# A change to a kernel

A Trainium2 kernel in Tile for eight cores. Each change is traced through the code before it is run; then its result is given, and at the end why.

## The inputs

From the reference program:

~~~python
kernel_name = 'mk_decoder_preln_d1_seqx_r2_2f8133'
~~~

The reference program's inputs, by name, type and shape, before any split over the cores:

~~~text
x: bfloat16 [32, 256, 512]
ctx_1024: bfloat16 [32, 256, 512]
L0_xattn_w_sim: bfloat16 [1536]
L0_xattn_b_sim: bfloat16 [1]
L0_xattn_W_qv: bfloat16 [2048, 512]
L0_xattn_b_qv: bfloat16 [512]
L0_ffn_W_r: bfloat16 [512, 512]
L0_ffn_W_k: bfloat16 [512, 512]
L0_ffn_W_v: bfloat16 [512, 512]
L0_ffn_mu_r: bfloat16 [512]
L0_ffn_mu_k: bfloat16 [512]
~~~

## The kernel

This version passes the check below.

~~~python
import math
import concourse.bass as bass
import concourse.tile as tile
from concourse import mybir
BF = mybir.dt.bfloat16
F32 = mybir.dt.float32
ALU = mybir.AluOpType
ACTF = mybir.ActivationFunctionType
AX = mybir.AxisListType
NB = 4
STAGGER = 10.0
P = 128
D = 512
H = 16
HD = 32
SC = 1.0 / math.sqrt(HD)
SHIFT = 45.0
SAFE = 1.015
ALL = ("core_a", "core_b", "hbm")
def input_shard_spec():
    return {"x": (ALL, None, None), "ctx_1024": (ALL, None, None)}
class Merge:
    def __init__(self):
        self.live, self.pe, self.done = [], 0.0, {}
    def add(self, key, gen, at=0.0, after=()):
        self.live.append([key, gen, at, tuple(after)])
    def run(self):
        while self.live:
            ready = [s for s in self.live if all(k in self.done for k in s[3])]
            s = min(ready, key=lambda t: max([t[2]] + [self.done[k] for k in t[3]]))
            t = max([s[2]] + [self.done[k] for k in s[3]])
            try:
                length, pe = next(s[1])
            except StopIteration:
                self.done[s[0]] = t
                self.live.remove(s)
                continue
            if pe:
                start = max(t, self.pe - length + pe)
                self.pe = max(t, self.pe) + pe
                t = start
            s[2] = t + length
def kernel(tc, ins, outs):
    nc = tc.nc
    x, ctx = ins["x"], ins["ctx_1024"]
    out = outs[0]
    groups = [list(range(8))]
    with (
        tc.tile_pool(name="const", bufs=1) as cp,
        tc.tile_pool(name="work", bufs=2) as wp,
        tc.tile_pool(name="small", bufs=4) as sp,
        tc.tile_pool(name="psS", bufs=3, space=bass.MemoryType.PSUM) as psS,
        tc.tile_pool(name="psM", bufs=4, space=bass.MemoryType.PSUM) as psM,
        tc.tile_pool(name="psW", bufs=1, space=bass.MemoryType.PSUM) as psW,
    ):
        xin = [cp.tile([P, 2, D], BF, name=f"xin{b}") for b in range(NB)]
        cin = [cp.tile([P, 2, D], BF, name=f"cin{b}") for b in range(NB)]
        for b in range(NB):
            nc.sync.dma_start(out=xin[b][:], in_=x[b].rearrange("(i p) d -> p i d", p=P))
        rows = cp.tile([20, P], BF, name="rows")
        nc.scalar.dma_start(out=rows[0:12, :], in_=ins["L0_xattn_w_sim"][:].rearrange("(r p) -> r p", p=P))
        nc.scalar.dma_start(out=rows[12:16, :], in_=ins["L0_ffn_mu_r"][:].rearrange("(r p) -> r p", p=P))
        nc.scalar.dma_start(out=rows[16:20, :], in_=ins["L0_ffn_mu_k"][:].rearrange("(r p) -> r p", p=P))
        bq = cp.tile([1, D], BF, name="bq")
        nc.scalar.dma_start(out=bq[:], in_=ins["L0_xattn_b_qv"][:].rearrange("(r p) -> r p", r=1))
        bs = cp.tile([1, 1], BF, name="bs")
        nc.scalar.dma_start(out=bs[:], in_=ins["L0_xattn_b_sim"][:].rearrange("(r p) -> r p", r=1))
        for b in range(NB):
            nc.sync.dma_start(out=cin[b][:], in_=ctx[b].rearrange("(i p) d -> p i d", p=P))
        wnat = {}
        for w in ("r", "k", "v"):
            wnat[w] = wp.tile([P, 4, D], BF, name="x1b", bufs=3)
            nc.sync.dma_start(out=wnat[w][:], in_=ins[f"L0_ffn_W_{w}"].rearrange("(k p) n -> p k n", p=P))
        wq = cp.tile([P, 16, D], BF, name="wq")
        wqv = ins["L0_xattn_W_qv"].rearrange("(k p) n -> p k n", p=P)
        for s in range(4):
            nc.sync.dma_start(out=wq[:, 4 * s : 4 * s + 4, :], in_=wqv[:, 4 * s : 4 * s + 4, :])
        ident = cp.tile([P, P], BF, name="ident")
        identf = cp.tile([P, P], F32, name="identf")
        nc.vector.memset(ident[:], 1.0)
        nc.gpsimd.affine_select(out=ident[:], in_=ident[:], pattern=[[1, P]], compare_op=ALU.is_equal, fill=0.0, base=0, channel_multiplier=-1)
        nc.vector.tensor_copy(out=identf[:], in_=ident[:])
        nhalf = cp.tile([P, 2], F32, name="nhalf")
        nc.vector.memset(nhalf[:], -0.5)
        onesr = cp.tile([1, P], BF, name="onesr")
        nc.vector.memset(onesr[:], 1.0)
        onec = cp.tile([P, 1], F32, name="onec")
        nc.vector.memset(onec[:], 1.0)
        mT = cp.tile([P, NB, 256], BF, name="mT")
        nc.vector.memset(mT[:], -SHIFT / SC)
        v1 = [cp.tile([P, 2, H, HD + 1], BF, name=f"v1_{b}") for b in range(NB)]
        for b in range(NB):
            nc.vector.memset(v1[b][:, :, :, HD : HD + 1], 1.0)
        selc = cp.tile([P, 32], F32, name="selc")
        nc.vector.tensor_reduce(out=selc[:], in_=ident[:].rearrange("p (j q) -> p q j", j=4), axis=AX.X, op=ALU.add)
        sel = cp.tile([P, 4, P], BF, name="sel")
        nc.vector.tensor_copy(out=sel[:], in_=selc[:, 0:4].unsqueeze(2).to_broadcast([P, 4, P]))
        negmask = cp.tile([P, 2, 256], F32, name="negmask")
        nc.gpsimd.memset(negmask[:], 0.0)
        nc.gpsimd.affine_select(out=negmask[:], in_=negmask[:], pattern=[[128, 2], [-1, 256]], compare_op=ALU.is_ge, fill=-1e30, base=0, channel_multiplier=1)
        cols = cp.tile([P, 20], F32, name="cols")
        colb = cp.tile([P, 20], BF, name="colb")
        pt = psM.tile([P, 4, 256], BF, name="pm")
        nc.tensor.transpose(pt[:, 0, 0:20], rows[:], ident[0:20, 0:20])
        nc.vector.tensor_copy(out=cols[:], in_=pt[:, 0, 0:20])
        nc.vector.tensor_copy(out=colb[:], in_=pt[:, 0, 0:20])
        bqb = cp.tile([P, D], F32, name="bqb")
        pm = psM.tile([P, 512], F32, name="pm")
        nc.tensor.matmul(pm[:], lhsT=onesr[:], rhs=bq[:], start=True, stop=True)
        nc.scalar.copy(out=bqb[:], in_=pm[:])
        def copy(eng, dst, src):
            if eng == "act":
                nc.scalar.copy(out=dst, in_=src)
            else:
                nc.vector.tensor_copy(out=dst, in_=src)
        def transpose8(dst, src, eng=("act", "act"), whole=False):
            pt = psM.tile([P, 4, 256], BF, name="pm")
            for i in range(2):
                for c in range(4):
                    nc.tensor.transpose(pt[:, c, i * P : (i + 1) * P], src(i, c), ident[:])
                if not whole:
                    copy(eng[i], dst[:, :, i * P : (i + 1) * P], pt[:, :, i * P : (i + 1) * P])
            if whole:
                copy(eng[0], dst, pt[:])
        def ln_rstd(var, rs):
            nc.gpsimd.tensor_scalar(out=rs, in0=var, scalar1=1e-5, scalar2=None, op0=ALU.add)
            nc.gpsimd.tensor_tensor(out=rs, in0=rs, in1=nhalf[:, 0 : rs.shape[1]], op=ALU.pow)
        def ln_apply(src, dst, mv, rs, i):
            nc.vector.tensor_scalar(out=dst, in0=src, scalar1=mv[:, i, 0:1], scalar2=rs[:, i : i + 1], op0=ALU.subtract, op1=ALU.mult)
        def layernorm(src, dst):
            mv = sp.tile([P, 2, 2], F32, name="mv", bufs=6)
            rs = sp.tile([P, 2], F32, name="rs", bufs=6)
            for i in range(2):
                st = sp.tile([P, 6], F32, name="st")
                nc.vector.bn_stats(out=st[:], in_=src[:, i, :])
                nc.vector.bn_aggr(out=mv[:, i, :], in_=st[:])
            ln_rstd(mv[:, :, 1], rs[:])
            for i in range(2):
                ln_apply(src[:, i, :], dst[:, i, :], mv, rs, i)
        xT = [cp.tile([P, 4, 256], BF, name=f"xT{b}") for b in range(NB)]
        mv1 = cp.tile([P, NB, 2, 2], F32, name="mv1")
        rs1 = cp.tile([P, NB, 2], F32, name="rs1")
        for b in range(NB):
            for i in range(2):
                st = sp.tile([P, 6], F32, name="st")
                nc.vector.bn_stats(out=st[:], in_=xin[b][:, i, :])
                nc.vector.bn_aggr(out=mv1[:, b, i, :], in_=st[:])
            ln_rstd(mv1[:, b, :, 1], rs1[:, b])
        r2 = cp.tile([P, 2 * NB], F32, name="r2")
        rsf = rs1[:].rearrange("p b i -> p (b i)")
        nc.vector.tensor_tensor(out=r2[:], in0=rsf, in1=rsf, op=ALU.mult)
        nc.vector.tensor_tensor(out=r2[:], in0=r2[:], in1=mv1[:].rearrange("p b i s -> p (b i) s")[:, :, 1], op=ALU.mult)
        nc.vector.tensor_scalar(out=r2[:], in0=r2[:], scalar1=SAFE, scalar2=None, op0=ALU.is_le)
        ch = psM.tile([P, 512], F32, name="pm")
        nc.tensor.matmul(ch[0:1, 0 : 2 * NB], lhsT=onec[:], rhs=r2[:], start=True, stop=True)
        flag = cp.tile([1, 1], mybir.dt.int32, name="flag")
        fsum = cp.tile([1, 1], F32, name="fsum")
        nc.vector.tensor_reduce(out=fsum[:], in_=ch[0:1, 0 : 2 * NB], axis=AX.X, op=ALU.add)
        nc.vector.tensor_copy(out=flag[:], in_=fsum[:])
        nsafe = nc.values_load(flag[0:1, 0:1], engines=[mybir.EngineType.PE, mybir.EngineType.DVE], min_val=0, max_val=2 * NB * P)
        xn = [wp.tile([P, 2, D], BF, name="xn", bufs=NB) for b in range(NB)]
        for b in range(NB):
            for i in range(2):
                ln_apply(xin[b][:, i, :], xn[b][:, i, :], mv1[:, b], rs1[:, b], i)
            transpose8(xT[b][:], lambda i, c: xn[b][:, i, c * P : (c + 1) * P], eng=("act", "dve"), whole=False)
        def values(b):
            for i in range(2):
                nc.gpsimd.tensor_copy(out=v1[b][:, i, :, 0:HD], in_=xn[b][:, i, :].rearrange("p (h e) -> p h e", h=H))
        values(0)
        ctxT = [cp.tile([P, 4, 256], BF, name=f"ctxT{b}") for b in range(NB)]
        def ctx_transpose(b):
            transpose8(ctxT[b][:], lambda i, c: cin[b][:, i, c * P : (c + 1) * P], eng=("dve", "dve"), whole=True)
        with tc.If(nsafe < 2 * NB * P):
            for b in range(NB):
                mq = sp.tile([P, 2, 4, 32], F32, name="mq", bufs=1)
                nc.vector.memset(mq[:], 0.0)
                for hp in range(8):
                    c, j0 = hp // 2, 2 * (hp % 2)
                    sm = wp.tile([P, 2, 2, 256], F32, name="sm", bufs=1)
                    for jj in range(2):
                        j = j0 + jj
                        ps = psS.tile([P, 2, 256], F32, name="ps")
                        xs = xT[b][32 * j : 32 * j + 32, c, :]
                        for i in range(2):
                            nc.tensor.matmul(ps[:, i, :], lhsT=xs[:, i * P : (i + 1) * P], rhs=xs, start=True, stop=True)
                        nc.vector.tensor_tensor(out=sm[:, jj], in0=ps[:], in1=negmask[:], op=ALU.add)
                    nc.vector.tensor_reduce(out=mq[:, :, j0 : j0 + 2, c].rearrange("p i j -> p j i"), in_=sm[:], axis=AX.X, op=ALU.max)
                for i in range(2):
                    pm = psM.tile([P, 512], F32, name="pm")
                    nc.tensor.transpose(pm[:, 0:128], mq[:, i].rearrange("p a b -> p (a b)"), identf[:])
                    nc.vector.tensor_scalar(out=mT[:, b, i * 128 : (i + 1) * 128], in0=pm[:, 0:128], scalar1=-1.0, scalar2=None, op0=ALU.mult)
        wT = {w: cp.tile([P, 4, D], BF, name=f"wT_{w}") for w in ("r", "k", "v")}
        def weights():
            for b in range(1, NB):
                values(b)
            for b in range(2):
                ctx_transpose(b)
                yield 1.0, 0.6
            for w in ("k", "r", "v"):
                for hf in range(2):
                    pt = psM.tile([P, 4, 256], BF, name="pm")
                    for c in range(4):
                        for i in range(2):
                            nc.tensor.transpose(pt[:, c, i * P : (i + 1) * P], wnat[w][:, 2 * hf + i, c * P : (c + 1) * P], ident[:])
                    dst = wT[w][:, :, hf * 256 : hf * 256 + 256]
                    if w == "v":
                        nc.vector.tensor_scalar(out=dst, in0=pt[:], scalar1=0.5, scalar2=None, op0=ALU.mult)
                    else:
                        nc.vector.tensor_copy(out=dst, in_=pt[:])
                    yield 1.0, 0.6
            for b in range(2, NB):
                ctx_transpose(b)
                yield 1.0, 0.6
        gat = [nc.dram_tensor(f"gat{b}", [8, P, 2 * D], BF) for b in range(NB - 1)]
        gl = [cp.tile([P, 8, D], BF, name=f"gl{i}") for i in range(2)]
        x1bs, x2s = {}, {}
        def attention(b):
            at = wp.tile([P, 2, H, HD], BF, name="at", bufs=1)
            pend = []
            def finish_pair():
                o, hp, pT = pend.pop(0)
                for jj in range(2):
                    h = 2 * hp + jj
                    for i, kk, kt in ((0, 0, 0), (1, 1, 0), (1, 2, 1)):
                        nc.tensor.matmul(o[:, i, h % 4, :], lhsT=pT[jj][:, kk, :], rhs=v1[b][:, kt, h, :], start=(kt == 0), stop=(i == kt))
                if hp % 2:
                    rc = sp.tile([P, 2, 4], F32, name="rc")
                    nc.vector.reciprocal(out=rc[:], in_=o[:, :, :, HD])
                    c = hp // 2
                    nc.vector.tensor_tensor(out=at[:, :, 4 * c : 4 * c + 4, :], in0=o[:, :, :, 0:HD], in1=rc[:].unsqueeze(3).to_broadcast([P, 2, 4, HD]), op=ALU.mult)
            for hp in range(8):
                c = hp // 2
                j0 = 2 * (hp % 2)
                ps = [psS.tile([P, 512], F32, name="ps") for _ in range(2)]
                xs = [xT[b][32 * j : 32 * j + 32, c, :] for j in (j0, j0 + 1)]
                ms = [mT[32 * j : 32 * j + 4, b, :] for j in (j0, j0 + 1)]
                ss = [sel[32 * j : 32 * j + 4, c, :] for j in (j0, j0 + 1)]
                for lo, hi, k in ((0, 256, 0), (256, 384, 128)):
                    for jj in range(2):
                        nc.tensor.matmul(ps[jj][:, lo:hi], lhsT=xs[jj][:, k : k + 128], rhs=xs[jj][:, k:256], start=True, stop=False)
                    for jj in range(2):
                        nc.tensor.matmul(ps[jj][:, lo:hi], lhsT=ss[jj], rhs=ms[jj][:, k:256], start=False, stop=True)
                pT = []
                for jj in range(2):
                    p = wp.tile([P, 3, 128], BF, name="pT", bufs=6)
                    pT.append(p)
                    nc.scalar.activation(out=p[:].rearrange("p k q -> p (k q)"), in_=ps[jj][:, 0:384], func=ACTF.Exp, scale=SC)
                    dg = p[:, 0:3:2, :]
                    nc.gpsimd.affine_select(out=dg, in_=dg, pattern=[[0, 2], [1, 128]], compare_op=ALU.is_ge, fill=0.0, base=0, channel_multiplier=-1)
                if hp % 2 == 0:
                    o = psM.tile([P, 2, 4, HD + 1], F32, name="pm")
                pend.append((o, hp, pT))
                if len(pend) > 1:
                    finish_pair()
                yield 1.0, 0.6
            finish_pair()
            nc.vector.tensor_tensor(out=xin[b][:], in0=xin[b][:], in1=at[:].rearrange("p i h e -> p i (h e)"), op=ALU.add)
            x1b = wp.tile([P, 2, D], F32, name="x1b", bufs=3)
            nc.gpsimd.tensor_tensor(out=x1b[:], in0=xin[b][:], in1=bqb[:].unsqueeze(1).to_broadcast([P, 2, D]), op=ALU.add)
            x1bs[b] = x1b
            yield 0.7, 0
        def xattn(b):
            enc = wp.tile([P, 2, D], BF, name="enc")
            layernorm(xin[b], enc)
            yield 3.3, 0
            encT = wp.tile([P, 4, 256], BF, name="encT")
            transpose8(encT[:], lambda i, c: enc[:, i, c * P : (c + 1) * P], eng=("act", "act"))
            yield 1.6, 0.5
            encS = wp.tile([P, 4, 256], BF, name="encS", bufs=1)
            for c in range(4):
                nc.vector.tensor_scalar(out=encS[:, c, :], in0=encT[:, c, :], scalar1=cols[:, 8 + c : 9 + c], scalar2=cols[:, 4 + c : 5 + c], op0=ALU.mult, op1=ALU.add)
            ch = psM.tile([P, 512], F32, name="pm")
            for i in range(2):
                for c in range(4):
                    nc.tensor.matmul(ch[:, i : i + 1], lhsT=encT[:, c, i * P : (i + 1) * P], rhs=colb[:, c : c + 1], start=(c == 0), stop=False)
                nc.tensor.matmul(ch[:, i : i + 1], lhsT=onesr[:], rhs=bs[:], start=False, stop=True)
            yield 1.2, 0.1
            sim = psM.tile([P, 512], F32, name="pm")
            mx = sp.tile([P, 2], F32, name="mx")
            nmx = sp.tile([P, 2], F32, name="nmx")
            A = wp.tile([P, 2, 256], BF, name="A", bufs=1)
            An = wp.tile([P, 2, 256], BF, name="An", bufs=1)
            sA = sp.tile([P, 2], F32, name="sA")
            rA = sp.tile([P, 2], F32, name="rA")
            m = sp.tile([P, 2], F32, name="m")
            for i in range(2):
                for c in range(4):
                    nc.tensor.matmul(sim[:, i * 256 : i * 256 + 256], lhsT=encS[:, c, i * P : (i + 1) * P], rhs=ctxT[b][:, c, :], start=(c == 0), stop=(c == 3))
                nc.vector.reduce_max(out=mx[:, i : i + 1], in_=sim[:, i * 256 : i * 256 + 256], axis=AX.X)
                nc.vector.tensor_scalar(out=nmx[:, i : i + 1], in0=mx[:, i : i + 1], scalar1=-1.0, scalar2=None, op0=ALU.mult)
                nc.scalar.activation(out=A[:, i, :], in_=sim[:, i * 256 : i * 256 + 256], func=ACTF.Exp, bias=nmx[:, i : i + 1], accum_out=sA[:, i : i + 1])
                yield 1.0, 0.5
            nc.vector.tensor_tensor(out=m[:], in0=ch[:, 0:2], in1=mx[:], op=ALU.add)
            for i in range(2):
                nc.tensor.matmul(ch[0:1, 8 + i * P : 8 + (i + 1) * P], lhsT=m[:, i : i + 1], rhs=identf[:], start=True, stop=True)
            for i in range(2):
                nc.vector.reciprocal(out=rA[:, i : i + 1], in_=sA[:, i : i + 1])
                nc.vector.tensor_scalar(out=An[:, i, :], in0=A[:, i, :], scalar1=rA[:, i : i + 1], scalar2=None, op0=ALU.mult)
            yield 0.5, 0.1
            AT = wp.tile([P, 2, 256], BF, name="AT", bufs=1)
            pt = psM.tile([P, 4, 256], BF, name="pm")
            for i in range(2):
                for jt in range(2):
                    nc.tensor.transpose(pt[:, jt, i * P : (i + 1) * P], An[:, i, jt * P : (jt + 1) * P], ident[:])
            nc.vector.tensor_copy(out=AT[:], in_=pt[:, 0:2, :])
            nb = sp.tile([1, 2], F32, name="nb")
            nc.vector.reduce_max(out=nb[:, 0:1], in_=ch[0:1, 8:264], axis=AX.X)
            nc.vector.tensor_scalar(out=nb[:, 1:2], in0=nb[:, 0:1], scalar1=-1.0, scalar2=None, op0=ALU.mult)
            er = sp.tile([1, 256], F32, name="er", bufs=2)
            es = sp.tile([1, 2], F32, name="es")
            nc.scalar.activation(out=er[:], in_=ch[0:1, 8:264], func=ACTF.Exp, bias=nb[:, 1:2], accum_out=es[:, 0:1])
            yield 1.0, 0.3
            hqT = wp.tile([P, 4, 256], BF, name="hqT", bufs=1)
            prod = wp.tile([P, 4, 256], BF, name="prod", bufs=1)
            ehc = wp.tile([P, 4, 256], BF, name="ehc", bufs=1)
            for cc in range(2):
                pq = psM.tile([P, 512], F32, name="pm")
                for k in range(2):
                    c = 2 * cc + k
                    for jt in range(2):
                        nc.tensor.matmul(pq[:, k * 256 : k * 256 + 256], lhsT=cin[b][:, jt, c * P : (c + 1) * P], rhs=AT[:, jt, :], start=(jt == 0), stop=(jt == 1))
                nc.scalar.copy(out=hqT[:, 2 * cc : 2 * cc + 2, :], in_=pq[:].rearrange("p (k t) -> p k t", k=2))
                nc.vector.tensor_tensor(out=prod[:, 2 * cc : 2 * cc + 2, :], in0=encT[:, 2 * cc : 2 * cc + 2, :], in1=hqT[:, 2 * cc : 2 * cc + 2, :], op=ALU.mult)
                if cc == 0:
                    nc.vector.reciprocal(out=es[:, 1:2], in_=es[:, 0:1])
                    for i in range(2):
                        nc.tensor.matmul(ch[:, 300 + i : 301 + i], lhsT=er[:, i * P : (i + 1) * P], rhs=es[:, 1:2], start=True, stop=True)
                    bt = sp.tile([P, 2], BF, name="bt")
                    nc.vector.tensor_copy(out=bt[:], in_=ch[:, 300:302])
                yield 0.9, 0.5
            for c in range(4):
                for i in range(2):
                    nc.tensor.matmul(ch[:, 304 + c : 305 + c], lhsT=enc[:, i, c * P : (c + 1) * P], rhs=bt[:, i : i + 1], start=(i == 0), stop=(i == 1))
            hc = sp.tile([P, 4], F32, name="hc")
            nc.vector.tensor_copy(out=hc[:], in_=ch[:, 304:308])
            for c in range(4):
                eng = nc.gpsimd if c < 2 else nc.vector
                eng.tensor_scalar(out=ehc[:, c, :], in0=encT[:, c, :], scalar1=hc[:, c : c + 1], scalar2=None, op0=ALU.mult)
            yield 0.6, 0.1
            x2 = wp.tile([P, 2, D], BF, name="x2")
            for i in range(2):
                pf = psM.tile([P, 512], F32, name="pm")
                for s, f in enumerate((encT, hqT, prod, ehc)):
                    for c in range(4):
                        nc.tensor.matmul(pf[:], lhsT=f[:, c, i * P : (i + 1) * P], rhs=wq[:, 4 * s + c, :], start=(s == 0 and c == 0), stop=(s == 3 and c == 3))
                    if s % 2:
                        yield 2.1, 2.1
                nc.vector.tensor_tensor(out=x2[:, i, :], in0=pf[:], in1=x1bs[b][:, i, :], op=ALU.add)
                x2s[b] = x2
                yield 0.3, 0
        def ffn(b):
            x2 = x2s[b]
            h = wp.tile([P, 2, D], BF, name="h", bufs=1)
            layernorm(x2, h)
            yield 3.3, 0
            hT = wp.tile([P, 4, 260], BF, name="hT", bufs=1)
            nc.gpsimd.memset(hT[:, :, 0:4], 0.0)
            transpose8(hT[:, :, 4:260], lambda i, c: h[:, i, c * P : (c + 1) * P], eng=("act", "act"))
            yield 1.6, 0.5
            df = wp.tile([P, 4, 256], BF, name="df", bufs=1)
            nc.vector.tensor_tensor(out=df[:], in0=hT[:, :, 4:260], in1=hT[:, :, 3:259], op=ALU.subtract)
            mix = {}
            for w, o in (("k", 16), ("r", 12)):
                mix[w] = wp.tile([P, 4, 256], BF, name=f"mix{w}")
                if w == "k":
                    for c in range(4):
                        nc.scalar.mul(out=mix[w][:, c, :], in_=df[:, c, :], mul=cols[:, o + c : o + c + 1])
                    nc.vector.tensor_tensor(out=mix[w][:], in0=mix[w][:], in1=hT[:, :, 3:259], op=ALU.add)
                else:
                    for c in range(4):
                        nc.vector.scalar_tensor_tensor(out=mix[w][:, c, :], in0=df[:, c, :], scalar=cols[:, o + c : o + c + 1], in1=hT[:, c, 3:259], op0=ALU.mult, op1=ALU.add)
                yield 1.6, 0
            ka = wp.tile([P, 4, 256], BF, name="ka", bufs=1)
            for cc in range(2):
                pk = psM.tile([P, 512], F32, name="pm")
                for q in range(2):
                    for c in range(4):
                        nc.tensor.matmul(pk[:, q * 256 : q * 256 + 256], lhsT=wT["k"][:, c, (2 * cc + q) * P : (2 * cc + q + 1) * P], rhs=mix["k"][:, c, :], start=(c == 0), stop=(c == 3))
                kk = ka[:, 2 * cc : 2 * cc + 2, :]
                nc.scalar.activation(out=kk, in_=pk[:].rearrange("p (k t) -> p k t", k=2), func=ACTF.Relu)
                nc.vector.tensor_tensor(out=kk, in0=kk, in1=kk, op=ALU.mult)
                yield 1.1, 1.1
            th = wp.tile([P, 2, D], BF, name="th")
            for i in range(2):
                pz = psM.tile([P, 512], F32, name="pm")
                for c in range(4):
                    nc.tensor.matmul(pz[:], lhsT=mix["r"][:, c, i * P : (i + 1) * P], rhs=wT["r"][:, c, :], start=(c == 0), stop=(c == 3))
                nc.scalar.activation(out=th[:, i, :], in_=pz[:], func=ACTF.Tanh, scale=0.5)
                yield 1.1, 1.1
            ot = wp.tile([P, 2 * D], BF, name="ot")
            for i in range(2):
                oi = ot[:, i * D : (i + 1) * D]
                pv = psM.tile([P, 512], F32, name="pm")
                for c in range(4):
                    nc.tensor.matmul(pv[:], lhsT=ka[:, c, i * P : (i + 1) * P], rhs=wT["v"][:, c, :], start=(c == 0), stop=(c == 3))
                nc.vector.scalar_tensor_tensor(out=oi, in0=th[:, i, :], scalar=1.0, in1=pv[:], op0=ALU.add, op1=ALU.mult)
                nc.vector.tensor_tensor(out=oi, in0=oi, in1=x2[:, i, :], op=ALU.add)
                if b == NB - 1:
                    inc = col.remote_dma_broadcast_einops(gl[i][:], oi, remote_sem=col.sems[b + i], repeat="R p f -> S p R f")
                    col.wait_inc(col.sems[b + i], inc, acquire=[gl[i][:]])
                    nc.sync.dma_start(out=outv[b, i], in_=gl[i][:])
                yield 1.1, 1.1
            if b < NB - 1:
                inc = col.remote_dma_broadcast_einops(gat[b][:], ot[:], remote_sem=col.sems[b], repeat="R p f -> S R p f")
                col.wait_inc(col.sems[b], inc, acquire=[gat[b][:]])
                for r in range(8):
                    nc.sync.dma_start(out=out[4 * r + b].rearrange("(i p) d -> p i d", p=P), in_=gat[b][r].rearrange("p (i d) -> p i d", i=2))
            yield 0, 0
        outv = out.rearrange("(r b) (i p) d -> b i p r d", b=NB, p=P)
        shared = [g[:] for g in gat] + [g[:] for g in gl]
        with tc.collective(replica_groups=groups, shared_outs=shared, sems=NB + 1) as col:
            m = Merge()
            m.add("w", weights())
            for b in range(NB):
                m.add(("a", b), attention(b), at=STAGGER * b)
                m.add(("x", b), xattn(b), after=[("a", b)])
                m.add(("f", b), ffn(b), after=[("x", b)])
            with tc.manual_schedule(engines={mybir.EngineType.PE}):
                m.run()
~~~

## The check

Each version is built for the chip and then run in the instruction-level simulator with its race detector on. The run must end, and the outputs must be finite and agree with the reference within bounds. A version can fail by a data race, a semaphore race, a deadlock, NaN or inf, wrong values, a read of memory that it has not written, or a refusal by the build. The simulator fills memory that was never written with NaN and refuses most reads of bytes that still belong to an earlier tile. Tile gives a tile its slot at its first write; tiles of one tag take their slots in the order in which the code first writes them, while other ready work may be reordered; a deadlock over slots is found when the kernel is built. The race detector takes semaphore waits and drains, with what follows from them, as order. Queue order serves between TensorE's matmuls and transposes, except in the row-tile case below; on another engine it does not order a compute instruction's write after an earlier compute instruction's read, whatever the distance. It also counts as data races, when nothing orders them, two engines on one PSUM bank and 32-partition quadrant, reads included; two matmuls from different row tiles of one tiling mode into one bank and quadrant; and two Pool instructions in which different Q7 cores both read or both write the same 16 partitions, the cores being counted from each operand's start partition. A wait on an engine's compute instruction covers its earlier compute instructions. Most reads of SBUF or PSUM bytes last written under another tensor's name are refused, padding included.

## Change 1, to the kernel above

~~~diff
--- before.py
+++ after.py
@@ -415,5 +415,5 @@
                 m.add(("a", b), attention(b), at=STAGGER * b)
                 m.add(("x", b), xattn(b), after=[("a", b)])
                 m.add(("f", b), ffn(b), after=[("x", b)])
-            with tc.manual_schedule(engines={mybir.EngineType.PE}):
+            with tc.manual_schedule(engines={mybir.EngineType.PE, mybir.EngineType.Activation, mybir.EngineType.DVE, mybir.EngineType.Pool}):
                 m.run()
~~~

### Trace

1. The diff has one hunk. `tc.manual_schedule(engines={mybir.EngineType.PE})` becomes PE, Activation, DVE and Pool. No buffer, bank, tag, semaphore, shape or index changes. What changes is that the ACT, DVE and Pool instructions which `m.run()` emits now keep emission order, as the PE ones already did.

2. No new operand or read appears, so engine legality, space and written bytes stay as they were. The live question is one of slots: does any tile's first write precede, on its own engine in emission order, an instruction that must release that slot? Formerly DVE, ACT and Pool work could be reordered around such a wait. The emission order comes from `Merge`, so its clock must be run. Rules: for `pe` nonzero, `start = max(t, self.pe - length + pe)`, `self.pe = max(t, self.pe) + pe`, and the next time is `start + length`.

3. First trips. w and a0 alternate from 0 under 1.0/0.6. a0 resumes at 0, 1.2, 2.4, 3.6, 4.8, 6.0, 7.2, 8.4, with its tail at 9.6, and is done at 10.3. w ends at 11.4. The tag `x1b`: `wnat` fills three slots; `x1bs[0]` is written at 9.6, after the r transposes emitted at 4.2 and 5.4. The r slot therefore frees from earlier PE work, and that suspicion closes.

4. Middle trip. a1 runs at 10, 11, ..., 17, tail 18, done 18.7. x0 starts at 10.3 and resumes at 13.6, 15.2, 16.4, 17.4, 18.4, 18.9, 19.9, 20.8, 21.7, 22.3. For `at` (`bufs=1`), at[1] is first written in trip hp=2 at 12, because `finish_pair` with hp=1 runs there; at[0] was last read at 9.6. That order is safe. at[2] is first written in a2's hp=2, after 20, and at[1] was last read at 18. Safe too.

5. Later trips, where PE gets crowded. a2: hp0 at 20→21, hp1→22.1, hp2→23.3 (PE 23.3). x0's first `pf` half at 22.3 takes PE to 25.4. a2 hp3 at 23.3 gives 26.0 (PE 26.0). x1 at 23.6 gives 26.1 (PE 26.1). x0 at 25.4 gives 28.2 (PE 28.2). a2 hp4 at 26.0 gives 28.8 (PE 28.8). x1 at 26.1 gives 29.3 (PE 29.3). x0 at 28.2 gives 28.5, then its second `pf` starts at 29.3 and resumes at 31.4 (PE 31.4). a2 hp5 at 28.8 gives 32.0 (PE 32.0). x1 at 29.3 gives 32.5 (PE 32.5).

6. a3 begins at `STAGGER * 3` = 30: hp0 gives 33.1 (PE 33.1). x0 at 31.4 gives 35.2 (PE 35.2). a2 hp6 at 32.0 gives 35.8 (PE 35.8). x1 at 32.5 gives 35.9. a3 hp1 at 33.1 gives 36.5 (PE 36.5). x0 closes at 35.5. a2 hp7 at 35.8 gives 37.1 (PE 37.1). x1 at 35.9 gives 37.4 (PE 37.4). The next smallest time is a3 hp2 at 36.5; a2's tail waits until 37.1.

7. What a3 hp2 emits at 36.5: `if len(pend) > 1: finish_pair()` pops hp=1, and `if hp % 2:` leads to `nc.vector.tensor_tensor(out=at[:, :, 4 * c : 4 * c + 4, :], ...)`, the first write of at[3]. The tag has one slot: `wp.tile([P, 2, H, HD], BF, name="at", bufs=1)`. It is still held by at[2], whose hp=7 write and whose reader `nc.vector.tensor_tensor(out=xin[b][:], ... in1=at[:]...)` are emitted at 37.1. All three are DVE instructions.

8. Before the change, DVE could run at[2]'s finish ahead of at[3]'s write, so the slot freed. Under the new set, DVE must issue at[3]'s write first; that write needs the slot, whose release needs later DVE instructions. The cycle closes on one queue, whatever PE does. VectorE's queue is strict FIFO by the Trainium skill's TensorE page, so nothing in hardware steps past it either.

9. Remaining places, briefly. `hqT`, `prod`, `ehc`: x0's last reads are emitted at 31.4, and x1 reaches `hqT` only after its 35.9 step, so those are ordered. `A`, `encS`: x1 writes at 23.6 and 26.1, after x0's use ended near 18.4. `x1bs[3]` comes after 36.5, and x0's last `x1bs[0]` read was emitted at 35.2, so Pool is clear there.

10. Forecast: the single `at` slot forms a certain cycle on DVE between batches 2 and 3, met when the kernel is built. Margin in the hand clock is 0.6 (36.5 against 37.1). No other fault precedes it.

Verdict before the run: it deadlocks (chance of passing: 6 in 100).

### Result

The version deadlocked.

~~~text
concourse.bass_interp.DeadlockException: Deadlock detected!
Tile at_1515 (needed by I-1670, InstTensorTensor from kernel.py::230) is waiting for a slot of tag 'at' (without tag= or offset=, a tile's tag is its name) of pool 'work' (bufs=1); all of that tag's slots are held by at_1280.
If the tiles on a line above must be live at the same time, raise bufs= for their tag or give some of them another tag.
Core 0, ins I-1678, InstReciprocal from kernel.py::228 deadlocked waiting for instruction I-1670, InstTensorTensor from kernel.py::230 to start in instruction I-1678
Core 0, ins I-1679, InstTensorTensor from kernel.py::230 deadlocked waiting for instruction I-1678, InstReciprocal from kernel.py::228 to complete in instruction I-1679
Core 0, ins I-1680, InstTensorTensor from kernel.py::257 deadlocked waiting for instruction I-1679, InstTensorTensor from kernel.py::230 to complete in instruction I-1680
Core 0, ins I-1682, InstTensorTensor from kernel.py::259 deadlocked waiting for instruction I-1680, InstTensorTensor from kernel.py::257 to complete in instruction I-1682
Core 0, ins I-1692, InstTensorTensor from kernel.py::323 deadlocked waiting for instruction I-1680, InstTensorTensor from kernel.py::257 to start in instruction I-1692
Core 0, ins I-1693, InstReciprocal from kernel.py::325 deadlocked waiting for instruction I-1692, InstTensorTensor from kernel.py::323 to start in instruction I-1693
Core 0, ins I-1694, InstMatmult from kernel.py::327 deadlocked waiting for instruction I-1693, InstReciprocal from kernel.py::325 to complete in instruction I-1694
Core 0, ins I-1695, InstMatmult from kernel.py::327 deadlocked waiting for instruction I-1693, InstReciprocal from kernel.py::325 to complete in instruction I-1695
Core 0, ins I-1695, InstMatmult from kernel.py::327 deadlocked waiting for instruction I-1694, InstMatmult from kernel.py::327 to start in instruction I-1695
Core 0, ins I-1697, InstTensorCopy from kernel.py::32
~~~

## Trying a fix

Steps 7 and 8 found it: `at_1515`, needed by I-1670 (line 230), is batch 3's `at`; `at_1280` holds the slot. The printout is cut. `bufs=2` supplies the slot. `hqT`, `prod`, `ehc` slip likewise: x3 writes them at 63.8 and 70.7, before x2's last reads at 70.5 and 73.9.

~~~diff
--- before.py
+++ after.py
@@ -216,5 +216,5 @@
         x1bs, x2s = {}, {}
         def attention(b):
-            at = wp.tile([P, 2, H, HD], BF, name="at", bufs=1)
+            at = wp.tile([P, 2, H, HD], BF, name="at", bufs=2)
             pend = []
             def finish_pair():
@@ -311,7 +311,7 @@
             nc.scalar.activation(out=er[:], in_=ch[0:1, 8:264], func=ACTF.Exp, bias=nb[:, 1:2], accum_out=es[:, 0:1])
             yield 1.0, 0.3
-            hqT = wp.tile([P, 4, 256], BF, name="hqT", bufs=1)
-            prod = wp.tile([P, 4, 256], BF, name="prod", bufs=1)
-            ehc = wp.tile([P, 4, 256], BF, name="ehc", bufs=1)
+            hqT = wp.tile([P, 4, 256], BF, name="hqT", bufs=2)
+            prod = wp.tile([P, 4, 256], BF, name="prod", bufs=2)
+            ehc = wp.tile([P, 4, 256], BF, name="ehc", bufs=2)
             for cc in range(2):
                 pq = psM.tile([P, 512], F32, name="pm")
~~~

At most two batches hold each of these four tags, so every first write finds a slot released earlier in emission order. The emission order is unchanged. Four extra slots of 2 KiB bring SBUF to roughly 185 KiB per partition, under about 208. Counted by the clock, `pm` peaks at exactly four and `pT` at six, both within bounds. The remaining risk is a miscounted tag or an order hazard outside the slots. Chance of passing: 84 in 100.

The patched version passed the check.

The run confirms that the four second slots together pass the check with all four engines still in the fixed order; it was not run on a chip. The patch cures the fault and keeps the whole change and its emission order, giving up 8 KiB of SBUF per partition. No run raised `at` alone, so the need for second slots of `hqT` and `prod` rests on the recount.

## Why change 1 failed

A slot is free only after the earlier tile's last access, and an engine under manual schedule cannot pass a blocked instruction; both come from the code and the message. Before the change only PE was fixed, so DVE could run batch 2's tail ahead of batch 3's first write into `at`.

On a chip. The build stops while the instructions are being ordered, so no program exists and nothing reaches a chip.

The trace in hindsight. Steps 6 and 7 decided it. The recount agrees: a2 hp=7 is emitted at 35.8 and leaves a2 at 37.1, while a3 hp=1 is emitted at 33.1 and leaves a3 at 36.5. The result settles the step 10 margin of 0.6 in favour of the deadlock. Step 9 holds for x0 against x1, though its 31.4 is the last read of `prod` and `ehc`, and that of `hqT` is emitted at 28.5. It does not reach x2 against x3, where the order turns round for these three tags. The patched version gives them second slots too, so its pass does not test them with one slot.

To carry over. When a change adds an engine to a fixed-order schedule, work out the emission order of interleaved generators through the last batch and check, for each tag with few slots, that the last access to the earlier tile whose slot is reused, on whatever engine, is emitted before the later tile's first write. An access emitted later on the same fixed-order engine makes a deadlock. One emitted later on another engine makes a deadlock only if it waits, directly or through other instructions, for the blocked write or for something behind it.
